# A change to a kernel

A Trainium2 kernel in raw Bass. Each change is traced through the code before it is run; then its result is given, and at the end why.

## The inputs

From the reference program:

~~~python
kernel_name = 'mk_seq_preln_d1_jaxref_r4_8a8dcb'
~~~

The reference program's inputs, by name, type and shape:

~~~text
L0_attn_x: float32 [4, 1024, 512]
L0_attn_Wq: float32 [512, 512]
L0_attn_bq: float32 [512]
L0_attn_Wk: float32 [512, 512]
L0_attn_bk: float32 [512]
L0_attn_Wv: float32 [512, 512]
L0_attn_bv: float32 [512]
L0_attn_Wo: float32 [512, 512]
L0_attn_bo: float32 [512]
L0_ffn_gate_up_packed: int32 [2816, 64]
L0_ffn_gate_up_scales: float16 [4, 2816]
L0_ffn_down_packed: int32 [512, 176]
L0_ffn_down_scales: float16 [11, 512]
~~~

## The kernel

This version passes the check below. Parts that the changes do not touch are left out, as marked.

~~~python
from contextlib import ExitStack
import numpy as np
import concourse.bass as bass
from concourse import mybir
P = 128
BATCH, SEQ, F = 4, 1024, 512
HEADS, HD = 8, 64
PAIRS = HEADS // 2
KT = F // P
ST = SEQ // P
NC = 512
FFN = 1408
FI = FFN // P
GROUPS = F // P
NIB = 8
LN_EPS, RMS_EPS = 1e-5, 1e-6
SCORE_SCALE = HEADS ** -0.5
UNITS = PAIRS * ST * 2
PV_UNITS = 4
LAG = 2
CHUNKS = BATCH * SEQ // NC
# ... lines 22 to 27 left out
class Ring:
    def __init__(self, uses, banks):
        self.number = {u: n for n, u in enumerate(uses)}
        self.bank = {u: n % banks for n, u in enumerate(uses)}
        self.turn = {u: n // banks for n, u in enumerate(uses)}
        self.total = len(uses)
        self.turns = [len(uses[k::banks]) for k in range(banks)]
def attention_schedule(last):
    filler = {g: [] for g in range(UNITS)}
    for i in range(EARLY_V, ST):
        filler[i - EARLY_V].append(("v", i))
    for c in range(UNITS // PV_UNITS - 1):
# ... lines 40 to 52 stand in the diff
            tail.append(("v", i - ST))
        if i >= 2:
# ... lines 55 to 61 stand in the diff
    with ctx:
        ffn_values = nc.dram_tensor("ffn_values", (FI, P, 3 * F), f32, kind="Internal").ap()
        x1_scratch = nc.dram_tensor("x1_scratch", (BATCH * ST, P, F), f32, kind="Internal").ap()
        x_parts_scratch = nc.dram_tensor("x_parts_scratch", (CHUNKS, P, 2, KT, NC), f32, kind="Internal").ap()
        ident = ctx.enter_context(nc.sbuf_tensor("ident", [P, P], f32))
        consts = ctx.enter_context(nc.sbuf_tensor("consts", [P, 2 * P], f32))
        bq_scaled = ctx.enter_context(nc.sbuf_tensor("bq_scaled", [P, PAIRS], f32))
        minus_half = ctx.enter_context(nc.sbuf_tensor("minus_half", [P, 4], f32))
        consts_of = {
            "gu": lambda g, t: consts[:, g * 2 * FI + t:g * 2 * FI + t + 1],
            "down": lambda i, j: consts[:, P + i * KT + j:P + i * KT + j + 1],
            "bk": lambda p: consts[:, P + 96 + p:P + 97 + p],
            "bq": consts[:, P + 64:P + 64 + PAIRS],
        }
        build_prep(nc, gu_packed, gu_scales, d_packed, d_scales, bq, bk, ident, consts, consts_of, bq_scaled,
                   minus_half, ffn_values)
        build_attention(nc, x, Wq, Wk, Wv, bv, Wo, bo, ident, consts_of, bq_scaled, minus_half, x1_scratch,
                        x_parts_scratch)
        build_ffn(nc, x1_scratch, x_parts_scratch, ffn_values, ident, consts_of, minus_half, out)
def build_prep(nc, gu_packed, gu_scales, d_packed, d_scales, bq, bk, ident, consts, consts_of, bq_scaled,
               minus_half, ffn_values):
# ... lines 83 to 87 left out
    SPANS = [(0, HALF_TILES * GW), (HALF_TILES * GW, WORDS)]
    SPAN = max(b - a for a, b in SPANS)
    STEPS = [(s, j) for s in range(len(SPANS)) for j in range(NIB)]
    TILES = [("gu", t) for t in range(2 * FI)] + [("down", i) for i in range(FI)]
    BANKS = 8
    ring = Ring(TILES, BANKS)
    ctx = ExitStack()
    with ctx:
        sb = lambda name, shape, dt: ctx.enter_context(nc.sbuf_tensor(name, shape, dt))
        sem = lambda name: ctx.enter_context(nc.semaphore(name))
# ... lines 98 to 107 left out
        rows = sb("rows", [P, 2, P], f32)
        psum = ctx.enter_context(nc.psum_tensor("prep_psum", [P, BANKS, NC], f32))
# ... lines 110 to 124 left out
        tiles_transposed = sem("tiles_transposed")
        tile_staged = [sem(f"tile_staged{k}") for k in range(BANKS)]
# ... lines 127 to 131 left out
        def staged(kind, n):
            if kind == "down":
                return stage[:, n, 2 * F:3 * F]
            return stage[:, n % FI, (n // FI) * F:(n // FI) * F + F]
        @block.sync
        def _(sp):
# ... lines 138 to 149 left out
            sp.dma_start(rows[64:64 + PAIRS, 1, :], bq.rearrange("(t p) -> t p", p=P)).then_inc(biases_loaded, 16)
            sp.dma_start(rows[96:96 + PAIRS, 1, :], bk.rearrange("(t p) -> t p", p=P)).then_inc(biases_loaded, 16)
            for use in TILES:
                kind, t = use
                i, third = (t, 2) if kind == "down" else (t % FI, t // FI)
                sp.wait_ge(tile_staged[ring.bank[use]], ring.turn[use] + 1)
                sp.dma_start(ffn_values[i][:, third * F:(third + 1) * F], staged(*use)).then_inc(values_stored, 16)
            sp.wait_ge(values_stored, 16 * len(TILES))
        @block.gpsimd
        def _(pool):
            nc.gpsimd.memset(minus_half[:], -0.5)
# ... lines 161 to 164 left out
            for k, (span, j) in enumerate(STEPS):
                n = SPANS[span][1] - SPANS[span][0]
                pool.wait_ge(terms_ready, k + 1)
                pool.wait_ge(first_sum_ready, k + 1)
                nc.gpsimd.tensor_tensor(twice[:, k % 2, 0:n], twice[:, k % 2, 0:n], over6[:, k % 2, 0:n],
# ... lines 170 to 175 stand in the diff
                if k >= 2:
                    act.wait_ge(values_done, k - 1)
                s = k % 2
                nc.scalar.activation(over4[:, s, 0:n], mag[:, s, 0:n], ACT.Relu, bias=-4.0).then_inc(mag_over4_ready, 1)
# ... lines 180 to 190 stand in the diff
                span, j = STEPS[k]
                a, b = SPANS[span]
                if j == 0:
                    dve.wait_ge(packed_loaded[span], 16 if span == 0 else 32)
                nc.vector.tensor_scalar(mag[:, k % 2, 0:b - a], packed[:, a:b], 4 * j, 7,
# ... lines 196 to 201 stand in the diff
            nc.vector.tensor_copy(rows[0:GROUPS * 2 * FI, 0, :], scales16[0:GROUPS * 2 * FI, 0, :])
            nc.vector.tensor_copy(rows[0:FI * KT, 1, :], scales16[0:FI * KT, 1, :]).then_inc(rows_cast, 1)
            codes(0)
            dve.wait_ge(consts_transposed, 1)
            nc.vector.tensor_copy(consts[:], psum[:, 0, 0:2 * P]).then_inc(consts_ready, 1)
            dve.wait_ge(consts_ready, 1)
            nc.vector.tensor_scalar(bq_scaled[:], consts_of["bq"], SCORE_SCALE, None,
                                    ALU.mult).then_inc(consts_ready, 1)
            for k in range(len(STEPS) + 1):
                if k + 1 < len(STEPS):
# ... lines 212 to 215 left out
                if k < len(STEPS):
                    n = SPANS[STEPS[k][0]][1] - SPANS[STEPS[k][0]][0]
                    dve.wait_ge(mag_over4_ready, k + 1)
                    nc.vector.tensor_tensor(twice[:, k % 2, 0:n], mag[:, k % 2, 0:n], over4[:, k % 2, 0:n],
                                            ALU.add).then_inc(first_sum_ready, 1)
                if k:
                    span, j = STEPS[k - 1]
                    n, s = SPANS[span][1] - SPANS[span][0], (k - 1) % 2
# ... lines 224 to 234 stand in the diff
            pe.wait_ge(rows_cast, 1)
            pe.wait_ge(biases_loaded, 32)
            nc.tensor.transpose(psum[:, 0, 0:P], rows[:, 0, :], ident[:])
            nc.tensor.transpose(psum[:, 0, P:2 * P], rows[:, 1, :], ident[:]).then_inc(consts_transposed, 1)
            pe.wait_ge(consts_ready, 1)
            for n, (kind, t) in enumerate(TILES):
                if n == 0:
                    pe.wait_ge(values_done, NIB)
                if n == HALF_TILES:
                    pe.wait_ge(values_done, 2 * NIB)
                if ring.turn[kind, t]:
                    pe.wait_ge(tile_staged[ring.bank[kind, t]], ring.turn[kind, t])
                for q in range(4):
                    at = t * F + q * P if kind == "gu" else 2 * FI * F + q * FFN + t * P
                    last = nc.tensor.transpose(psum[:, ring.bank[kind, t], q * P:(q + 1) * P],
                                               values[:, at:at + P], ident[:])
                last.then_inc(tiles_transposed, 1)
def build_attention(nc, x, Wq, Wk, Wv, bv, Wo, bo, ident, consts_of, bq_scaled, minus_half, x1_scratch,
                    x_parts_scratch):
# ... lines 254 to 256 left out
    PER_PAIR = UNITS // PAIRS
    PV_CHUNKS = UNITS // PV_UNITS
    PV_TOKENS = PV_UNITS // 2 * P
    first = Ring([("xt", i) for i in range(ST)] + [("qk", 0, n) for n in range(4)]
                 + [("v", i) for i in range(EARLY_V)], 2)
    body, last_row = (Ring([u for g in range(UNITS) for u in filler[g]] + [u for u in tail if u[0] != "x1t"], 2)
                      for filler, tail in (schedule, last_schedule))
    assert first.total % 2 == 0 and body.total % 2 == 0
    qk_order = {u: n for n, u in enumerate(u for g in range(UNITS) for u in schedule[0][g] if u[0] == "qk")}
    PROBS = 4
    ctx = ExitStack()
    with ctx:
        sb = lambda name, shape, dt=f32: ctx.enter_context(nc.sbuf_tensor(name, shape, dt))
        sem = lambda name: ctx.enter_context(nc.semaphore(name))
        wq, wk, wv, wo = (sb(n, [P, KT, F]) for n in ("wq", "wk", "wv", "wo"))
        bv_rows, bo_rows = sb("bv_rows", [P, F]), sb("bo_rows", [P, F])
        x_in = sb("x_in", [P, 2, F])
        stats = sb("stats", [P, 2, 6])
# ... lines 275 to 281 stand in the diff
        q_parts = [sb(f"q_parts{n}", [P, 2, SEQ], f32r) for n in range(2)]
        k_high = [sb(f"k_high{n}", [P, 2, SEQ], f32r) for n in range(2)]
        k_low = [sb(f"k_low{n}", [P, 2, SEQ], f32r) for n in range(2)]
        v = sb("v", [P, ST, F])
        neg_max = sb("neg_max", [P, PROBS, 1])
        sums = sb("sums", [P, 2, PV_UNITS])
        recip = sb("recip", [P, 2, PV_UNITS])
        recip_wide = sb("recip_wide", [P, 2, PV_UNITS, HD])
# ... lines 290 to 292 left out
        featsT = sb("featsT", [P, PAIRS, SEQ])
# ... lines 294 to 308 left out
        x1_parts = probs[:, PROBS - 2:, :].bitcast(f32r).rearrange("p s (n k t) -> p s n k t", n=2, k=KT)
# ... lines 310 to 313 left out
        x_loaded = [sem(f"x_loaded{n}") for n in range(2)]
        x_first_loaded = [sem(f"x_first_loaded{n}") for n in range(2)]
# ... lines 316 to 327 left out
        x1_transposed = sem("x1_transposed")
        x1_high_ready = sem("x1_high_ready")
        x1_split = sem("x1_split")
# ... lines 331 to 338 stand in the diff
        scores_done = sem("scores_done")
        max_ready = sem("max_ready")
        exp_done = sem("exp_done")
# ... lines 342 to 347 left out
        general_done = sem("general_done")
        emptied = [sem(f"general_emptied{n}") for n in range(2)]
        block = ctx.enter_context(nc.Block(name="attention"))
        def ring_of(b):
            return first if b is None else last_row if isinstance(b, int) else body
        def done(use, b=None):
            if b is None:
                return first.number[use] + 1
            return b * body.total + (first.total + ring_of(b).number[use] + 1)
        def empty(use, b=None):
            if b is None:
                return first.turn[use] + 1
            return b * body.turns[0] + (first.turns[0] + ring_of(b).turn[use] + 1)
# ... lines 361 to 376 left out
        def _(sp):
            def load_x(i, source, free):
                sp.wait_ge(norm_done, free)
                sp.dma_start(x_in[:, i % 2, :], source).then_inc(x_loaded[i % 2], 16)
# ... lines 381 to 386 left out
            for half in range(2):
                tiles = slice(half * ST // 2, (half + 1) * ST // 2)
                sp.dma_start(x_first[:, tiles, :], x_tiles[tiles].rearrange("t p f -> p t f")
                             ).then_inc(x_first_loaded[half], 16)
# ... lines 391 to 396 left out
            sp.sem_inc(last_row_stored, 1)
            def program(b, filler, tail):
                for i in range(2):
                    sp.dma_start(residual[:, i, :], tile_at(x_tiles, b * ST + i)).then_inc(residual_loaded[i], 16)
                if not isinstance(b, int):
                    for i in range(ST):
                        load_x(i, tile_at(x_tiles, (b + 1) * ST + i), b * ST + (ST + i - 1))
# ... lines 404 to 415 left out
                    sp.wait_ge(stored[n], b * (16 * ST // 2) + 16 * ST // 2)
                    sp.wait_ge(parts_stored[n], b * (32 * ST // 2) + 32 * ST // 2)
                sp.sem_inc(last_row_stored, 1)
# ... lines 419 to 428 stand in the diff
                pool.wait_ge(high_ready, count)
                parts = q_parts[s] if n < 2 else k_high[s]
                low = q_parts[s] if n < 2 else k_low[s]
                for h in range(2):
                    own, other = slice(h * HD, (h + 1) * HD), slice((1 - h) * HD, (2 - h) * HD)
                    for m, rows in enumerate((other,) if n < 2 else (own, other)):
                        nc.gpsimd.tensor_tensor(low[rows, h, tok], qk_full[own, n % 2, :],
                                                parts[own, h, tok].bitcast(f32), ALU.subtract
                                                ).then_inc(low_ready, 1)
                        pool.wait_ge(low_ready, ops_before + ((1 if n < 2 else 2) * h + m + 1))
            def scale_of_x1(i, b):
                s = i % 2
                pool.wait_ge(x1_step, b * (4 * ST) + (4 * i + 4))
                nc.gpsimd.tensor_tensor(x1_rstd[:, s, :], x1_var_eps[:, s, :], minus_half[:, 0:1],
                                        ALU.pow).then_inc(x1_rstd_ready, 1)
                pool.wait_ge(x1_rstd_ready, b * ST + (i + 1))
                nc.gpsimd.tensor_tensor(x1_shift[:, s, :], x1_minus_mean[:, s, :], x1_rstd[:, s, :],
                                        ALU.mult).then_inc(x1_shift_ready, 1)
            for half in range(2):
                tiles = slice(half * ST // 2, (half + 1) * ST // 2)
                pool.wait_ge(first_var_ready, half + 1)
                nc.gpsimd.tensor_tensor(first_rstd[:, tiles], first_var_eps[:, tiles], minus_half[:], ALU.pow
                                        ).then_inc(first_rstd_ready, 1)
            for n in range(4):
                low_parts(("qk", 0, n), n + 1, low_ops(n))
            pool.wait_ge(wo_loaded, 32)
            def program(b, filler, tail):
# ... lines 456 to 462 stand in the diff
                                      b * low_ops(QK_ROW) + low_ops(4 + qk_order[use]))
                for i in range(ST + 1):
                    if i < ST:
                        pool.wait_ge(residual_loaded[i % 2], b * (16 * ST // 2) + 16 * (i // 2 + 1))
                        nc.gpsimd.tensor_tensor(residual[:, i % 2, :], residual[:, i % 2, :], bo_rows[:],
                                                ALU.add).then_inc(residual_ready, 1)
# ... lines 469 to 472 left out
        def _(act):
            def copy_out(use, b=None, split=None):
                kind = use[0]
                bank = ring_of(b).bank[use]
                if kind == "xt":
                    act.wait_ge(general_done, done(use, b))
                    i = use[1]
                    nc.scalar.activation(xnT[:, :, i * P:(i + 1) * P], general_psum[:, bank, :].rearrange(
                        "p (k t) -> p k t", k=KT), ACT.Copy).then_inc(emptied[bank], 1)
                if kind == "qk":
                    _, p, n = use
                    act.wait_ge(general_done, done(use, b))
                    if split is not None:
                        act.wait_ge(low_ready, split)
                    bias, scale = (bq_scaled[:, p:p + 1], SCORE_SCALE) if n < 2 else (consts_of["bk"](p), 1.0)
                    nc.scalar.activation(qk_full[:, n % 2, :], general_psum[:, bank, :], ACT.Identity, bias=bias,
                                         scale=scale).then_inc(emptied[bank], 1)
                if kind == "pv":
                    c = use[1]
                    act.wait_ge(general_done, done(use, b))
                    nc.scalar.activation(recip_cols[:, c % 2, :], general_psum[:, bank, PV_TOKENS:],
                                         ACT.Copy).then_inc(cols_ready, 1)
            def copy_transposed(g, b):
                _, st, h = unit(g)
                c = g // PV_UNITS
                act.wait_ge(transposed, b * (2 * UNITS) + (2 * PROBS + 2 * g + 1))
                nc.scalar.activation(probsT[:, c % 2, 0:4, h, st % 2 * P:(st % 2 + 1) * P],
                                     transpose_psum[:, 0, :].rearrange("p (k t) -> p k t", k=4),
                                     ACT.Copy).then_inc(copied_low, 1)
# ... lines 502 to 505 left out
            def high_x1(i, b):
# ... lines 507 to 511 left out
                nc.scalar.activation(x1_parts[:, i % 2, 0], transpose_psum[:, i % 2, :].rearrange(
                    "p (k t) -> p k t", k=KT), ACT.Copy).then_inc(x1_high_ready, 1)
            act.sem_inc(exp_done, 2)
            act.sem_inc(copied_low, 1)
            for i in range(ST):
                copy_out(("xt", i))
            for n in range(4):
                copy_out(("qk", 0, n), None, low_ops(n - 1) if n >= 2 else None)
            def program(b, filler, tail):
                for g in range(UNITS + LAG):
                    short = g >= UNITS or not filler[g]
                    if g >= LAG and short:
                        copy_transposed(g - LAG, b)
                    if g < UNITS:
                        act.wait_ge(max_ready, b * UNITS + (g + 1))
                        if g == PROBS - 2:
                            act.wait_ge(last_row_stored, b + 1)
                        act.wait_ge(transposed, b * (2 * UNITS) + (2 * g + 2))
                        nc.scalar.activation(probs[:, g % PROBS, :], score_psum[:, g % 2, :], ACT.Exp,
                                             bias=neg_max[:, g % PROBS, :],
                                             accum_out=sums[:, g // PV_UNITS % 2, g % PV_UNITS:g % PV_UNITS + 1],
                                             ).then_inc(exp_done, 1)
                        for use in filler[g]:
                            copy_out(use, b, b * low_ops(QK_ROW) + low_ops(3 + qk_order[use])
# ... lines 536 to 543 stand in the diff
                        normalise_x1(tail[n - 1][1], b)
            batch_rows(act, program)
        @block.vector
        def _(dve):
            def tile_stats(i, loads, tile):
                s = i % 2
                dve.wait_ge(x_loaded[s], loads)
                nc.vector.bn_stats(stats[:, s, :], x_in[:, s, :]).then_inc(stats_step, 1)
                dve.wait_ge(stats_step, tile * 2 + 1)
                dve.sem_inc(stats_seen, 1)
                nc.vector.bn_aggr(mean_var[:, s, :], stats[:, s, :]).then_inc(stats_step, 1)
# ... lines 555 to 568 stand in the diff
                dve.wait_ge(emptied[ring_of(b).bank[use]], empty(use, b))
                high = q_parts[s] if n < 2 else k_high[s]
                for h in range(2):
                    own, other = slice(h * HD, (h + 1) * HD), slice((1 - h) * HD, (2 - h) * HD)
                    for rows in ((own,) if n < 2 else (own, other)):
                        last = nc.vector.tensor_copy(high[rows, h, tok], qk_full[own, n % 2, :])
                last.then_inc(high_ready, 1)
            def copy_out(use, b=None):
                kind, bank = use[0], ring_of(b).bank.get(use)
                if kind == "v":
                    dve.wait_ge(general_done, done(use, b))
                    nc.vector.tensor_tensor(v[:, use[1], :], general_psum[:, bank, :], bv_rows[:],
                                            ALU.add).then_inc(emptied[bank], 1)
                if kind == "pv":
                    c = use[1]
                    p, tok = place(c)
                    dve.wait_ge(cols_ready, b * PV_CHUNKS + (c + 1))
                    nc.vector.tensor_tensor(featsT[:, p, tok], general_psum[:, bank, 0:PV_TOKENS],
                                            recip_cols[:, c % 2, :], ALU.mult).then_inc(emptied[bank], 1)
                if kind == "wo":
                    i = use[1]
                    dve.wait_ge(general_done, done(use, b))
                    dve.wait_ge(residual_ready, b * ST + (i + 1))
                    if i < 2:
                        dve.wait_ge(last_row_stored, b + 1)
                    else:
                        dve.wait_ge(stored[i % 2], b * (16 * ST // 2) + 16 * (i // 2))
                        dve.wait_ge(x1_norm_done, b * ST + (i - 1))
                    nc.vector.tensor_tensor(x1_out[:, i % 2, :], general_psum[:, bank, :], residual[:, i % 2, :],
                                            ALU.add).then_inc(emptied[bank], 1)
                    stats_of_x1(use, b)
                if kind == "x1t":
                    i = use[1]
                    dve.wait_ge(x1_high_ready, b * ST + (i + 1))
                    nc.vector.tensor_tensor(x1_parts[:, i % 2, 1], transpose_psum[:, i % 2, :].rearrange(
                        "p (k t) -> p k t", k=KT), x1_parts[:, i % 2, 0].bitcast(f32), ALU.subtract
                        ).then_inc(x1_split, 1)
            def stats_of_x1(use, b):
# ... lines 607 to 611 left out
                dve.sem_inc(x1_stats_seen, 1)
                nc.vector.bn_aggr(x1_mean_var[:, s, :], x1_stats[:, s, :]).then_inc(x1_step, 1)
                dve.wait_ge(x1_step, before + 2)
                nc.vector.tensor_scalar(x1_var_eps[:, s, :], x1_mean_var[:, s, 1:2], LN_EPS, None,
                                        ALU.add).then_inc(x1_step, 1)
                nc.vector.tensor_scalar(x1_minus_mean[:, s, :], x1_mean_var[:, s, 0:1], -1.0, None,
                                        ALU.mult).then_inc(x1_step, 1)
            def copy_transposed(g, b):
                _, st, h = unit(g)
                c = g // PV_UNITS
                dve.wait_ge(transposed, b * (2 * UNITS) + (2 * PROBS + 2 * g + 2))
# ... lines 623 to 625 left out
                if g % PV_UNITS == PV_UNITS - 1:
                    dve.wait_ge(exp_done, b * UNITS + (2 + g + 1))
                    nc.vector.reciprocal(recip[:, c % 2, :], sums[:, c % 2, :]).then_inc(recip_step, 1)
                    dve.wait_ge(recip_step, b * PV_CHUNKS + (c + 1))
                    nc.vector.tensor_copy(recip_wide[:, c % 2], recip[:, c % 2, :].rearrange(
                        "p (u o) -> p u o", o=1).to_broadcast([P, PV_UNITS, HD])).then_inc(recip_ready, 1)
            dve.sem_inc(copied_high, 1)
            dve.sem_inc(x1_split, 1)
            def first_statistics(half):
                tiles = range(half * ST // 2, (half + 1) * ST // 2)
                span = slice(tiles[0], tiles[-1] + 1)
                dve.wait_ge(x_first_loaded[half], 16)
# ... lines 638 to 643 left out
                nc.vector.tensor_scalar(first_var_eps[:, span], first_mean_var[:, span, 1], LN_EPS, None,
                                        ALU.add).then_inc(first_var_ready, 1)
            def first_normalise(half):
# ... lines 647 to 649 left out
                nc.vector.scalar_tensor_tensor(first_shift[:, span], first_mean_var[:, span, 0], -1.0,
                                               first_rstd[:, span], ALU.mult, ALU.mult).then_inc(first_shift_ready, 1)
                dve.wait_ge(first_shift_ready, half + 1)
                for i in tiles:
                    if i >= 2:
                        dve.wait_ge(general_done, done(("xt", i - 2)))
                    nc.vector.tensor_scalar(xn[:, i % 2, :], x_first[:, i, :], first_rstd[:, i:i + 1],
                                            first_shift[:, i:i + 1], ALU.mult, ALU.add).then_inc(norm_done, 1)
# ... lines 658 to 661 left out
            for n in range(4):
                high_parts(("qk", 0, n))
            dve.wait_ge(wv_loaded, 32)
            for i in range(EARLY_V):
                copy_out(("v", i))
            def program(b, filler, tail):
                for g in range(UNITS + LAG):
                    if g < UNITS:
                        dve.wait_ge(scores_done, b * UNITS + (g + 1))
                        nc.vector.tensor_reduce(neg_max[:, g % PROBS, :], score_psum[:, g % 2, :], AX.X, ALU.max,
                                                negate=True).then_inc(max_ready, 1)
# ... lines 673 to 680 stand in the diff
                        copy_transposed(g - LAG, b)
                    if g < UNITS:
                        for use in filler[g]:
                            if use[0] == "qk":
                                high_parts(use, b)
                for use in tail:
                    copy_out(use, b)
            batch_rows(dve, program)
        @block.tensor
        def _(pe):
            def project(use, b=None):
                ring = ring_of(b)
                bank = ring.bank[use]
                out_bank = general_psum[:, bank, :]
                if b is not None:
                    pe.wait_ge(emptied[bank], b * body.turns[0] + (first.turns[0] + ring.turn[use]))
                elif first.turn[use]:
                    pe.wait_ge(emptied[bank], first.turn[use])
                kind = use[0]
                if kind == "xt":
                    i = use[1]
                    pe.wait_ge(norm_done, (i + 1) if b is None else b * ST + (ST + i + 1))
# ... lines 703 to 705 left out
                elif kind == "qk":
                    _, p, n = use
                    w = wq if n < 2 else wk
                    for k in range(KT):
                        last = nc.tensor.matmul(out_bank, w[:, k, p * P:(p + 1) * P],
                                                xnT[:, k, n % 2 * NC:(n % 2 + 1) * NC], start=k == 0,
                                                stop=k == KT - 1)
                elif kind == "v":
                    i = use[1]
                    for k in range(KT):
                        last = nc.tensor.matmul(out_bank, xnT[:, k, i * P:(i + 1) * P], wv[:, k, :], start=k == 0,
                                                stop=k == KT - 1)
                elif kind == "pv":
                    c = use[1]
                    p, _ = place(c)
                    g = c * PV_UNITS + PV_UNITS - 1
                    pe.wait_ge(copied_low, b * UNITS + (1 + g + 1))
                    pe.wait_ge(copied_high, b * UNITS + (1 + g + 1))
# ... lines 724 to 729 left out
                    for m in range(PV_UNITS // 2):
                        last = nc.tensor.transpose(out_bank[:, PV_TOKENS + m * P:PV_TOKENS + (m + 1) * P],
                                                   recip_wide[:, c % 2, 2 * m:2 * m + 2, :].rearrange(
# ... lines 733 to 739 stand in the diff
                        last = nc.tensor.matmul(out_bank, featsT[:, p, i * P:(i + 1) * P], wo[:, p, :],
                                                start=p == 0, stop=p == PAIRS - 1)
                last.then_inc(general_done, 1)
            def scores(g, b):
# ... lines 744 to 747 left out
                pe.wait_ge(exp_done, b * UNITS + (g + 1))
                for n in range(2):
                    for k_part in (k_high, k_low):
                        last = nc.tensor.matmul(score_psum[:, g % 2, n * NC:(n + 1) * NC],
                                                q_parts[s][:, h, st * P:(st + 1) * P],
                                                k_part[s][:, h, n * NC:(n + 1) * NC], start=k_part is k_high,
                                                stop=k_part is k_low)
                last.then_inc(scores_done, 1)
            def transpose_x1(i, b):
# ... lines 757 to 759 left out
                for k in range(KT):
# ... lines 761 to 763 left out
            def transposes(g, b):
                pe.wait_ge(exp_done, b * UNITS + (2 + g + 1))
                if g == 0:
                    pe.wait_ge(x1_split, b * ST + 1)
                for n, copied in enumerate((copied_low, copied_high)):
                    pe.wait_ge(copied, b * UNITS + (g + 1))
# ... lines 770 to 774 left out
            pe.sem_inc(transposed, 2 * PROBS)
            for i in range(ST):
                project(("xt", i))
            pe.wait_ge(emptied[first.bank["xt", ST - 1]], empty(("xt", ST - 1)))
            pe.wait_ge(wqk_loaded, 32)
            for n in range(4):
                project(("qk", 0, n))
# ... lines 782 to 784 left out
            pe.wait_ge(wo_loaded, 32)
            def program(b, filler, tail):
                for g in range(UNITS + LAG):
# ... lines 788 to 795 stand in the diff
                        transposes(g - LAG, b)
                for use in tail:
                    if use[0] == "x1t":
# ... lines 799 to 802 left out
def ffn_uses():
    gate_up = lambda i: [("gate_up", i, n) for n in range(2 * GROUPS)]
    down = lambda i: [("down", i, j) for j in range(KT)]
    back = [("y", r) for r in range(CT)]
    start = down(0) + [u for i in range(3, AHEAD) for u in gate_up(i) + down(i - 2)]
    start = start[:-KT]
    shared = down(LATE_DOWN) + [u for i in range(AHEAD, FI) for u in gate_up(i) + down(i - 2)]
    first = gate_up(0) + gate_up(1) + gate_up(2) + start
    body = shared + gate_up(0) + down(FI - 2) + gate_up(1) + down(FI - 1) + gate_up(2) + back + start
    last = shared + down(FI - 2) + down(FI - 1) + back
    return first, body, last
def build_ffn(nc, x1_scratch, x_parts_scratch, ffn_values, ident, consts_of, minus_half, out):
    f32, f32r = mybir.dt.float32, mybir.dt.float32r
    ALU, ACT, AX = mybir.AluOpType, mybir.ActivationFunctionType, mybir.AxisListType
    BANKS = 8
    first_uses, body_uses, last_uses = ffn_uses()
    first, body, last_ring = Ring(first_uses, BANKS), Ring(body_uses, BANKS), Ring(last_uses, BANKS)
# ... lines 820 to 823 left out
    with ctx:
        sb = lambda name, shape, dt=f32: ctx.enter_context(nc.sbuf_tensor(name, shape, dt))
        sem = lambda name: ctx.enter_context(nc.semaphore(name))
        w = sb("w", [P, FI, 3 * KT, P], f32r)
        residual = sb("residual2", [P, CT, F])
        x_parts = sb("x_parts", [P, 2, 2, KT, NC], f32r)
# ... lines 830 to 835 left out
        down_part = sb("down_part", [P, SLOTS, KT // 2, NC])
        yT = sb("yT", [P, KT, NC])
        y = sb("y", [P, CT, F])
        square = sb("square", [P, F])
        square_sum = sb("square_sum", [P, CT])
        mean_square = sb("mean_square", [P, CT])
# ... lines 842 to 847 stand in the diff
        emptied = [sem(f"bank_emptied{n}") for n in range(BANKS)]
        gate_sum_ready = sem("gate_sum_ready")
        up_sum_ready = sem("up_sum_ready")
# ... lines 851 to 864 left out
        class Phase:
            def __init__(self, c, ring, chunk):
                self.c, self.ring, self.chunk = c, ring, chunk
            def bank(self, use):
                return self.ring.bank[use]
            def done(self, use):
                return self.total(body.total, first.total) + self.ring.number[use] + 1
# ... lines 872 to 878 left out
            def chunk_of(self, use):
                kind, i = use[0], use[1]
                if self.ring is body and (kind == "gate_up" and i < AHEAD or kind == "down" and i < LATE_DOWN):
                    return self.chunk + 1
                return self.chunk
# ... lines 884 to 899 left out
        def wait_freed(eng, semaphore, i, count):
# ... lines 901 to 907 left out
        def _(sp):
            x1_chunks = x1_scratch.rearrange("(c r) p f -> c p r f", r=CT)
            def chunk_at(c):
                return x1_chunks[c] if isinstance(c, int) else \
                    x1_chunks[bass.ds(c, 1)].rearrange("a p r f -> (a p) r f")
            def load_x(c):
                source = x_parts_scratch[c] if isinstance(c, int) else \
                    x_parts_scratch[bass.ds(c, 1)].rearrange("a p n k t -> (a p) n k t")
                slot = x_parts[:, c] if isinstance(c, int) else \
                    x_parts[:, bass.ds(c % 2, 1)].rearrange("p a n k t -> p (a n) k t")
                sp.dma_start(slot.bitcast(f32), source).then_inc(x_loaded, 16)
            def load_residual(c):
                sp.dma_start(residual[:], chunk_at(c)).then_inc(residual_loaded, 16)
            def store(c):
# ... lines 922 to 924 left out
                sp.wait_ge(out_stored, c * (16 * CT) + 16 * CT)
                sp.sem_inc(y_free, 1)
            def load_w(i):
# ... lines 928 to 943 stand in the diff
            store(BODIES - 1)
            load_residual(BODIES)
            store(BODIES)
        @block.gpsimd
        def _(pool):
            def program(ph, uses):
                for use in uses:
                    kind = use[0]
                    if kind == "gate_up":
                        _, i, n = use
                        s, which = i % SLOTS, n // GROUPS
                        if n % GROUPS == GROUPS - 1:
# ... lines 956 to 958 left out
                            nc.gpsimd.tensor_tensor(gate_up_sum[:, s, which, :], part[:, s, 2 * which, :],
                                                    part[:, s, 2 * which + 1, :], ALU.add
                                                    ).then_inc((gate_sum_ready, up_sum_ready)[which], 1)
                        if ph.ring is body and (i, n) == (5, 2):
                            inverse_rms(ph.chunk)
                    elif kind == "down":
                        _, i, j = use
                        if i and on_gpsimd(j):
                            pool.wait_ge(emptied[ph.bank(use)], emptied_value(ph, use))
                            if i > 1:
                                pool.wait_ge(y_added, added(ph.chunk_of(use), i - 1, j))
# ... lines 970 to 979 left out
        def _(act):
            def program(ph, uses):
                for use in uses:
                    kind, bank = use[0], ph.bank(use)
                    if kind == "gate_up":
                        _, i, n = use
                        s = i % SLOTS
                        if n % 2 == 0:
                            wait_freed(act, gate_sum_ready if n < GROUPS else up_sum_ready, i, ph.tile(use))
                            act.wait_ge(products_done, ph.done(use))
# ... lines 990 to 999 left out
                    elif kind == "down":
                        _, i, j = use
                        if on_gpsimd(j):
                            target = down_slot(i, j) if i else yT[:, j, :]
                            if i > SLOTS and on_gpsimd(j):
                                act.wait_ge(y_added, added(ph.chunk_of(use), i - SLOTS, j))
                            act.wait_ge(products_done, ph.done(use))
# ... lines 1007 to 1010 left out
                    elif kind == "y":
                        r = use[1]
                        act.wait_ge(products_done, ph.done(use))
                        if r == 0:
                            act.wait_ge(y_free, ph.chunk + 1)
                        nc.scalar.activation(y[:, r, :], psum[:, bank, :], ACT.Copy).then_inc(emptied[bank], 1)
# ... lines 1017 to 1027 left out
            def round_h(i, tile):
                act.wait_ge(h_ready, tile + 1)
                nc.scalar.activation(h_high[:, i % SLOTS, :], h[:, i % SLOTS, :],
                                     ACT.Copy).then_inc(h_high_ready, 1)
            phases(act, program)
        @block.vector
        def _(dve):
            def multiply_h(i, tile):
                dve.wait_ge(silu_ready, tile + 1)
                dve.wait_ge(up_sum_ready, tile + 1)
                nc.vector.tensor_tensor(h[:, i % SLOTS, :], silu[:, i % SLOTS, :], gate_up_sum[:, i % SLOTS, 1, :],
                                        ALU.mult).then_inc(h_ready, 1)
# ... lines 1040 to 1048 left out
            def finish(chunk, r):
                dve.wait_ge(inv_rms_ready, chunk + 1)
                dve.wait_ge(residual_loaded, chunk * 16 + 16)
                nc.vector.scalar_tensor_tensor(y[:, r, :], y[:, r, :], inv_rms[:, r:r + 1], residual[:, r, :],
                                               ALU.mult, ALU.add).then_inc(out_ready, 1)
            def program(ph, uses):
                for use in uses:
                    kind, bank = use[0], ph.bank(use)
                    if kind == "gate_up":
# ... lines 1058 to 1060 left out
                        if n % 2:
                            pair = ("gate_up", i, n - 1)
                            dve.wait_ge(emptied[ph.bank(pair)], emptied_value(ph, pair))
                            dve.wait_ge(products_done, ph.done(use))
                            nc.vector.scalar_tensor_tensor(part[:, s, n // 2, :], psum[:, bank, :],
                                                           group_scale(use), part[:, s, n // 2, :], ALU.mult,
                                                           ALU.add).then_inc(emptied[bank], 1)
# ... lines 1068 to 1076 left out
                    elif kind == "down":
                        _, i, j = use
                        if not on_gpsimd(j):
# ... lines 1080 to 1083 left out
                            dve.wait_ge(products_done, ph.done(use))
                            if i == 0:
                                op = nc.vector.tensor_scalar(yT[:, j, :], psum[:, bank, :], scale, None, ALU.mult)
                            else:
                                op = nc.vector.scalar_tensor_tensor(yT[:, j, :], psum[:, bank, :], scale,
                                                                    yT[:, j, :], ALU.mult, ALU.add)
                            op.then_inc(emptied[bank], 1)
                        if j == KT - 1:
                            if ph.ring is last_ring and i == FI - 3:
                                multiply_h(FI - 1, ph.chunk * FI + (FI - 1))
                                low_h(FI - 2, ph.chunk * FI + (FI - 2))
                            elif i < FI - 1 or ph.ring is body:
                                low_h((i + 1) % FI, ph.tile(use) + 1)
                if ph.ring is last_ring:
# ... lines 1098 to 1102 left out
        def _(pe):
            def program(ph, uses):
                for use in uses:
                    kind, bank = use[0], ph.bank(use)
                    if not (ph.ring is first and first.turn[use] == 0):
                        pe.wait_ge(emptied[bank], ph.turn(use))
# ... lines 1109 to 1116 stand in the diff
                            last = nc.tensor.matmul(psum[:, bank, :], w[:, i, which * KT + k, :],
                                                    x_part(ph.chunk_of(use), part, k), start=part == 0,
                                                    stop=part == 1)
                    elif kind == "down":
# ... lines 1121 to 1123 left out
                        for moving in (h_high, h_low):
                            last = nc.tensor.matmul(psum[:, bank, :], w[:, i, 2 * KT + j, :],
                                                    moving[:, i % SLOTS, :], start=moving is h_high,
                                                    stop=moving is h_low)
                    elif kind == "y":
                        r = use[1]
                        if r == 0:
                            for j in range(KT):
# ... lines 1132 to 1136 left out
                        for j in range(KT):
# ... lines 1138 to 1148 left out
def kernel(**inputs):
# ... lines 1150 to 1155 left out
    for name in _INS:
        a = _np.ascontiguousarray(inputs[name])
        arrays[f"in_{name}_dram"] = a
        args.append(nc.dram_tensor(f"in_{name}_dram", a.shape, _mybir.dt.from_np(a.dtype), kind="ExternalInput").ap())
    for i, (shape, dtype) in enumerate(_OUTS):
        dt = _mybir.dt.from_np(_np.dtype(dtype))
        args.append(nc.dram_tensor(f"out_{i}_dram", shape, dt, kind="ExternalOutput").ap())
# ... lines 1163 to 1165 left out
~~~

## The check

Each version is built for the chip and then run in the instruction-level simulator with its race detector on. The run must end, and the outputs must be finite and agree with the reference within bounds. A version can fail by a data race, a semaphore race, a deadlock, NaN or inf, wrong values, a read of memory that it has not written, or a refusal by the build. The simulator fills memory that was never written with NaN and refuses most reads of bytes that still belong to an earlier tile.

## Change 1, to the kernel above

~~~diff
--- before.py
+++ after.py
@@ -40,13 +40,15 @@
         filler[PV_UNITS * c + PV_UNITS + LAG + 1].append(("pv", c))
     per_pair = UNITS // PAIRS
     for p in range(PAIRS - 1 if last else PAIRS):
-        for n, u in enumerate((1, 5, 9, 12) if 0 < p < PAIRS - 1 else (5, 8, 10, 13)):
+        for n, u in enumerate(((5, 8, 10, 13), (1, 5, 9, 12), (1, 4, 7, 10), (0, 5, 9, 13))[p]):
             filler[per_pair * p + u].append(("qk", (p + 1) % PAIRS, n))
     if not last:
         for i in range(ST):
-            filler[per_pair * (PAIRS - 1) - ST // 2 + 1 + i].insert(0, ("xt", i))
-    tail = [("pv", UNITS // PV_UNITS - 1)]
+            filler[stats_unit(i) + 2].insert(0, ("xt", i))
+    tail = []
     for i in range(ST + 2):
+        if i == 2:
+            tail.append(("pv", UNITS // PV_UNITS - 1))
         if i < ST:
             tail.append(("wo", i))
         elif not last:
@@ -55,7 +57,7 @@
             tail.append(("x1t", i - 2))
     return filler, tail
 def stats_unit(i):
-    return UNITS // PAIRS * (PAIRS - 1) - ST // 2 + 1 + i - 2
+    return (41, 42, 43, 44, 45, 47, 48, 50)[i]
 def build(nc, x, Wq, bq, Wk, bk, Wv, bv, Wo, bo, gu_packed, gu_scales, d_packed, d_scales, out):
     f32, f32r, i32, f16 = mybir.dt.float32, mybir.dt.float32r, mybir.dt.int32, mybir.dt.float16
     ctx = ExitStack()
@@ -170,6 +172,11 @@
                                         ALU.add).then_inc(sum_ready, 1)
         @block.scalar
         def _(act):
+            def stage_tile(n):
+                use = TILES[n]
+                act.wait_ge(tiles_transposed, n + 1)
+                nc.scalar.activation(staged(*use), psum[:, ring.bank[use], :],
+                                     ACT.Copy).then_inc(tile_staged[ring.bank[use]], 1)
             for k, (span, j) in enumerate(STEPS):
                 n = SPANS[span][1] - SPANS[span][0]
                 act.wait_ge(codes_ready, k + 1)
@@ -180,11 +187,10 @@
                 nc.scalar.activation(over6[:, s, 0:n], mag[:, s, 0:n], ACT.Relu, bias=-12.0, scale=2.0)
                 nc.scalar.activation(half[:, s, 0:n], sign[:, s, 0:n], ACT.Copy, bias=0.5,
                                      scale=-0.125).then_inc(terms_ready, 1)
-            for n, use in enumerate(TILES):
-                if n % 2 == 0:
-                    act.wait_ge(tiles_transposed, n + 1)
-                    nc.scalar.activation(staged(*use), psum[:, ring.bank[use], :],
-                                         ACT.Copy).then_inc(tile_staged[ring.bank[use]], 1)
+                if k > NIB:
+                    stage_tile(2 * (k - NIB - 1))
+            for n in range(2 * (NIB - 1), len(TILES), 2):
+                stage_tile(n)
         @block.vector
         def _(dve):
             def codes(k):
@@ -196,6 +202,11 @@
                                         ALU.logical_shift_right, ALU.bitwise_and)
                 nc.vector.tensor_scalar(sign[:, k % 2, 0:b - a], packed[:, a:b], 4 * j, 8,
                                         ALU.logical_shift_right, ALU.bitwise_and).then_inc(codes_ready, 1)
+            def stage_tile(n):
+                use = TILES[n]
+                dve.wait_ge(tiles_transposed, n + 1)
+                nc.vector.tensor_copy(staged(*use), psum[:, ring.bank[use], :]).then_inc(
+                    tile_staged[ring.bank[use]], 1)
             nc.vector.memset(rows[:], 0.0).then_inc(rows_zeroed, 1)
             dve.wait_ge(scales_loaded, 32)
             dve.wait_ge(rows_zeroed, 1)
@@ -224,11 +235,10 @@
                     dve.wait_ge(sum_ready, k)
                     nc.vector.tensor_tensor(nibble_view(span, j), twice[:, s, 0:n], half[:, s, 0:n],
                                             ALU.mult).then_inc(values_done, 1)
-            for n, use in enumerate(TILES):
-                if n % 2 == 1:
-                    dve.wait_ge(tiles_transposed, n + 1)
-                    nc.vector.tensor_copy(staged(*use), psum[:, ring.bank[use], :]).then_inc(
-                        tile_staged[ring.bank[use]], 1)
+                if NIB < k < len(STEPS):
+                    stage_tile(2 * (k - NIB - 1) + 1)
+            for n in range(2 * (NIB - 1) + 1, len(TILES), 2):
+                stage_tile(n)
         @block.tensor
         def _(pe):
             pe.wait_ge(ident_ready, 1)
@@ -275,7 +285,6 @@
         mean_var = sb("mean_var", [P, 2, 2])
         var_eps = sb("var_eps", [P, 2, 1])
         rstd = sb("rstd", [P, 2, 1])
-        shift = sb("shift", [P, 2, 1])
         xn = sb("xn", [P, 2, F])
         xnT = sb("xnT", [P, KT, SEQ])
         qk_full = sb("qk_full", [P, 2, NC])
@@ -331,8 +340,7 @@
         residual_ready = sem("residual_ready")
         stats_step, stats_seen = sem("stats_step"), sem("stats_seen")
         var_ready = sem("var_ready")
-        rstd_ready = sem("rstd_ready")
-        shift_ready = sem("shift_ready")
+        rstd_ready, rstd_seen = sem("rstd_ready"), sem("rstd_seen")
         norm_done = sem("norm_done")
         high_ready = sem("high_ready")
         low_ready = sem("low_ready")
@@ -419,10 +427,15 @@
             batch_rows(sp, program)
         @block.gpsimd
         def _(pool):
-            def inverse_std(i, count):
-                pool.wait_ge(var_ready, count)
-                nc.gpsimd.tensor_tensor(rstd[:, i % 2, :], var_eps[:, i % 2, :], minus_half[:, 0:1],
+            def normalise(i, tile):
+                s = i % 2
+                pool.wait_ge(var_ready, tile + 1)
+                nc.gpsimd.tensor_tensor(rstd[:, s, :], var_eps[:, s, :], minus_half[:, 0:1],
                                         ALU.pow).then_inc(rstd_ready, 1)
+                pool.wait_ge(rstd_ready, tile + 1)
+                pool.sem_inc(rstd_seen, 1)
+                nc.gpsimd.tensor_scalar(xn[:, s, :], x_in[:, s, :], mean_var[:, s, 0:1], rstd[:, s, :],
+                                        ALU.subtract, ALU.mult).then_inc(norm_done, 1)
             def low_parts(use, count, ops_before):
                 _, p, n = use
                 s, tok = p % 2, slice(n % 2 * NC, (n % 2 + 1) * NC)
@@ -456,7 +469,7 @@
                 for g in range(UNITS):
                     for i in range(ST):
                         if stats_unit(i) == g and not isinstance(b, int):
-                            inverse_std(i, b * ST + (i + 1))
+                            normalise(i, b * ST + i)
                     for use in filler[g]:
                         if use[0] == "qk":
                             low_parts(use, b * QK_ROW + (4 + qk_order[use] + 1),
@@ -536,8 +549,9 @@
                                      if use[0] == "qk" else None)
                     if g >= LAG and not short:
                         copy_transposed(g - LAG, b)
-                copy_out(tail[0], b)
                 for n, use in enumerate(tail):
+                    if use[0] == "pv":
+                        copy_out(use, b)
                     if use[0] == "x1t":
                         high_x1(use[1], b)
                     if n and tail[n - 1][0] == "wo":
@@ -555,14 +569,6 @@
                 dve.wait_ge(stats_step, tile * 2 + 2)
                 nc.vector.tensor_scalar(var_eps[:, s, :], mean_var[:, s, 1:2], LN_EPS, None,
                                         ALU.add).then_inc(var_ready, 1)
-            def normalise(i, tile):
-                s = i % 2
-                dve.wait_ge(rstd_ready, tile + 1)
-                nc.vector.scalar_tensor_tensor(shift[:, s, :], mean_var[:, s, 0:1], -1.0, rstd[:, s, :], ALU.mult,
-                                               ALU.mult).then_inc(shift_ready, 1)
-                dve.wait_ge(shift_ready, tile + 1)
-                nc.vector.tensor_scalar(xn[:, s, :], x_in[:, s, :], rstd[:, s, :], shift[:, s, :], ALU.mult,
-                                        ALU.add).then_inc(norm_done, 1)
             def high_parts(use, b=None):
                 _, p, n = use
                 s, tok = p % 2, slice(n % 2 * NC, (n % 2 + 1) * NC)
@@ -673,8 +679,6 @@
                         for i in range(ST):
                             if stats_unit(i) == g and not isinstance(b, int):
                                 tile_stats(i, b * (16 * ST // 2) + 16 * (i // 2 + 1), b * ST + i)
-                            if stats_unit(i) + 1 == g and not isinstance(b, int):
-                                normalise(i, b * ST + i)
                         for use in filler[g]:
                             copy_out(use, b)
                     if g >= LAG:
@@ -733,7 +737,7 @@
                                                        "p u d -> p (u d)"), ident[:])
                 elif kind == "wo":
                     i = use[1]
-                    if i == 0:
+                    if i == ST - 2:
                         feats = ("pv", PV_CHUNKS - 1)
                         pe.wait_ge(emptied[ring.bank[feats]], empty(feats, b))
                     for p in range(PAIRS):
@@ -788,8 +792,8 @@
                     if g < UNITS:
                         scores(g, b)
                         for use in filler[g]:
-                            if use == ("qk", 0, 0):
-                                rows = ("xt", ST - 1)
+                            if use in (("qk", 0, 0), ("qk", 0, 1)):
+                                rows = ("xt", (use[2] + 1) * ST // 2 - 1)
                                 pe.wait_ge(emptied[ring_of(b).bank[rows]], empty(rows, b))
                             project(use, b)
                     if g >= LAG:
@@ -842,6 +846,7 @@
         inv_rms = sb("inv_rms", [P, CT])
         psum = ctx.enter_context(nc.psum_tensor("ffn_psum", [P, BANKS, NC], f32))
         w_loaded = [sem(f"w_loaded{i}") for i in range(FI)]
+        x_first_loaded = [sem(f"x_parts_first_loaded{k}") for k in range(KT)]
         x_loaded = sem("x_parts_loaded")
         residual_loaded = sem("residual2_loaded")
         products_done = sem("products_done")
@@ -928,16 +933,17 @@
                 sp.dma_start(w[:, i].rearrange("p k n -> p (k n)").bitcast(f32),
                              ffn_values[i]).then_inc(w_loaded[i], 16)
             load_w(0)
-            load_x(0)
+            for k in range(KT):
+                sp.dma_start(x_parts[:, 0, :, k, :].bitcast(f32), x_parts_scratch[0][:, :, k, :]
+                             ).then_inc(x_first_loaded[k], 16)
             for i in range(1, FI):
                 load_w(i)
             sp.sem_inc(y_free, 1)
             load_residual(0)
-            sp.wait_ge(x_loaded, 16)
             load_x(1)
             with sp.Fori(0, BODIES - 1) as c:
                 sp.wait_ge(products_done, Phase(c, body, c).done(("gate_up", FI - 1, 2 * GROUPS - 1)))
-                sp.wait_ge(x_loaded, c * 16 + 32)
+                sp.wait_ge(x_loaded, c * 16 + 16)
                 load_x(c + 2)
                 store(c)
                 load_residual(c + 1)
@@ -1109,8 +1115,10 @@
                     if kind == "gate_up":
                         _, i, n = use
                         which, k = n // GROUPS, n % GROUPS
-                        if n == 0 and i == 0:
-                            pe.wait_ge(x_loaded, ph.chunk_of(use) * 16 + 16)
+                        if i == 0 and ph.ring is first and n < GROUPS:
+                            pe.wait_ge(x_first_loaded[n], 16)
+                        if i == 0 and ph.ring is body and n == 0:
+                            pe.wait_ge(x_loaded, ph.chunk_of(use) * 16)
                         if n == 0 and not (ph.ring is body and i < AHEAD):
                             pe.wait_ge(w_loaded[i], 16)
                         for part in range(2):
~~~

### Trace

1. The diff in order:
- `attention_schedule`: new units for qk, `xt` at `stats_unit(i) + 2`, last `pv` moved behind `wo` 1 in the tail.
- `stats_unit`: a table of eight units.
- prep scalar and vector: `stage_tile` interleaved with the decode steps (`stage`, prep PSUM, `tile_staged`).
- `shift`, `shift_ready` removed; `rstd_seen` added.
- gpsimd: `inverse_std` becomes `normalise`, writing `xn`; called at `stats_unit(i)`.
- scalar tail: `copy_out` of the `pv` in its new place.
- vector: `normalise` removed, with its call at `stats_unit(i) + 1`.
- tensor: `wo` wait moved to `i == ST - 2`; qk waits for 0 and 1.
- FFN: `x_first_loaded[k]`, x chunk 0 in four DMAs, `x_loaded` counts lowered by 16.

2. Schedule numbers. UNITS = 64, 16 per pair. The qk units are 5,8,10,13; 17,21,25,28; 33,36,39,42; 48,53,57,61. `pv` c stands at 4c + 7, up to 63. Statistics are at 41,42,43,44,45,47,48,50, and `xt` 0 to 7 at 43,44,45,46,47,49,50,52. The last `("qk", 3, n)` at 42 precedes `xt` 0 at 43 on PE, and ACT copies into `xnT` only after `general_done` of that `xt`, so old `xnT` readers are finished. `("qk", 0, 0)` at 48 reads tiles 0 to 3 and waits for `("xt", 3)`; `("qk", 0, 1)` at 53 waits for `("xt", 7)`. The K halves at 57 and 61 follow both. Slot 0 of the q and k parts is last used by pair 2, through unit 47; `high_parts` for pair 0 starts after `scores_done` for unit 48. This closes.

3. Tail: can `wo` 0 read `featsT` before `pv` 12 to 14 have written it? The ring order at the end is `pv` 12, qk, `pv` 13, qk, `pv` 14, `wo` 0, `wo` 1, `pv` 15, `wo` 2. `pv` 14 waits for `pv` 13's bank to be emptied, and `pv` 13 waited for `pv` 12's. `wo` 0 and 1 need `pv` 12; `wo` 2 and 3 need 13. `wo` 1 waits for the bank of `pv` 14, before `wo` 4 and 5. `wo` 6 waits for `pv` 15 explicitly. ACT runs `normalise_x1(0)`, then the `pv` copy, then `normalise_x1(1)`; DVE runs `wo` 0, `wo` 1, `pv`, `wo` 2. `wo` 2 needs norm count 1, given at ACT's n = 1. No cycle is visible. The body ring keeps 56 uses, which is even.

4. Pool `normalise`, operands first. All are SBUF, so PSUM is not involved. `pool.wait_ge(var_ready, tile + 1)` covers `mean_var`, since DVE waited for `stats_step` tile * 2 + 2 before `var_eps`; it also carries the `x_loaded` wait for `x_in`. `rstd` is covered by `rstd_ready`. The cross-core GpSimd hazard is met by that wait too. `load_x(i)` waits for `norm_done` of tile i − 2, so `x_in`, `mean_var` and `var_eps` slots are free when reused.

5. Is the destination `xn[:, s, :]` free? From tile 2 on, its last reader is PE's `xt` i − 2, the transposes in `project`. In the first pass DVE waits `general_done` of `("xt", i - 2)`. In the body neither the old nor the new `normalise` has that wait. The old one ran at `stats_unit(i) + 1` = 44 + i after `scores_done` for unit 44 + i; PE issues `scores(44 + i)` after filler 43 + i, which held `xt` i − 2. The old order therefore came from that extra unit, through the score matmul's completion; the Trainium skill's tensor engine page says matmuls start and complete in program order.

6. New order, trip i = 2. DVE enters `tile_stats(2)` at g = 43 after `scores_done` of b * 64 + 44, which is `scores(43)`. PE's program is `scores(g, b)`, then `for use in filler[g]`. Filler 43 begins with `xt` 0, inserted at 0, so `xt` 0 comes after the increment DVE waited for. DVE runs the statistics before `copy_out` of filler 43. Then `var_ready` releases Pool, which writes `xn[:, 0, :]` for tile 2 while `xt` 0 may still read `xn[:, 0, :]`.

7. Does another path order them? `x_loaded` for tile 2 comes from `load_x(2)`, which waits `norm_done` of b * 8 + 9: tile 0 normalised, not transposed. Earlier Pool work at g = 42 is `low_parts` of `("qk", 3, 3)`, fed by DVE's `high_ready` at unit 42, before `xt` 0. The `rstd_ready` wait is Pool's own, and `rstd_seen` is only incremented. DVE's earlier `copy_transposed(40)` at g = 42 depends on PE's work at unit 42. None reaches `xt` 0 at 43. PE could lag between `scores(43)` and `xt` 0, with Pool already released.

8. Other trips: i = 3 has statistics at 44 and `xt` 1 at 44, the same hole; i = 4 has 45 against `xt` 2 at 45, the same. For i = 5, statistics 47 against `xt` 3 at 46 is ordered; i = 6, 48 against 47, and i = 7, 50 against 49, are ordered as well. Three pairs per non-last batch are unordered write-after-read.

9. Prep: k = 9 to 15 stages tiles 0 to 12 on ACT and 1 to 13 on DVE, and the trailing loops begin at 14 and 15, so each tile is staged once. PE's first half waits `values_done` 8. If HALF_TILES were 13 or less, a tile staged in the loop would wait for step 16 and stall; its definition is left out. Thirty-three tiles' worth of data split in two spans suggests about 16. Whether `stage` shares bytes with the decode buffers is also in omitted lines.

10. FFN: `load_x(1)` gives `x_loaded` 16; body chunk 0 asks (0 + 1) * 16; Fori waits c * 16 + 16 before `load_x(c + 2)`. The first ring waits on `x_first_loaded[n]` for n = 0 to 3, and the later n reuse the same k. The last ring has no `gate_up` 0. These close.

11. The finding is the unordered reuse of `xn` slots for tiles 2, 3 and 4. It does not need a certain schedule for a detector that follows ordering rather than timing. In practice Pool may arrive late and leave correct values, which is the main way this could go unnoticed. The forecast is a data race between PE's `xt` transposes and Pool's `normalise` write.

Verdict before the run: it fails with a data race (chance of passing: 14 in 100).

### Result

The version failed with a data race.

~~~text
RaceCondition: Single-core race (core 0)
WRITE(xn) without proper synchronization with prior op READ(xn) which is PE instruction #929, but this WRITE is only synchronized with PE instructions through #928.
Prior Instruction I-5880 :  PE Matmult wait:S[norm_done]>=R[PE_tmp_5877] out=[dt.float32@general_psum_set+512:[[1024, 128], [1, 128]]] in=[dt.float32@ident_set:[[128, 128], [1, 128]], dt.float32@xn_set:[[1024, 128], [1, 128]]] start_tensor_calc=True stop_tensor_calc=True is_transpose=True tile_size=(128, 128) tile_position=(0, 0) 
Current Instruction I-1234 :  PL TensorScalarPtr out=[dt.float32@xn_set:[[1024, 128], [1, 512]]] in=[dt.float32@x_in_set:[[1024, 128], [1, 512]], dt.float32@mean_var_set:[[4, 128], [1, 1]], dt.float32@rstd_set:[[2, 128], [1, 1]]] op0=AluOpType.subtract reverse0=False op1=AluOpType.mult reverse1=False apply_transpose=False is_tensor_scalar_addr=False is_scalar_tensor_tensor=False is_tensor_tensor_scan=False negate_second_output=False  update:S[norm_done]++1
~~~

## Trying a fix

Steps 5 to 7 found it. The READ, PE #929, is an `xt` transpose behind `norm_done`; Pool I-1234 writes `xn_set` at offset 0, slot 0. PE ordering through #928 fits step 6's `scores(43)` before `xt` 0. `normalise` lacks a wait on `general_done` of tile i - 2.

~~~diff
--- before.py
+++ after.py
@@ -470,4 +470,6 @@
                     for i in range(ST):
                         if stats_unit(i) == g and not isinstance(b, int):
+                            if i >= 2:
+                                pool.wait_ge(general_done, done(("xt", i - 2), b))
                             normalise(i, b * ST + i)
                     for use in filler[g]:
~~~

The `general_done` wait puts each body write of `xn` behind the last transpose of `xt` i - 2, tiles 3 and 4 included. For i = 2, 3 and 4 that `xt` sits in the same unit, but it needs only bank copies by ACT and DVE and an earlier `norm_done`, none of which waits for the blocked Pool work, so no cycle appears. The risk is a later fault in the tail or the FFN that this race hid. Chance of passing: 84 in 100.

The patched version failed with a data race.

~~~text
RaceCondition: Serialization hazard (Pool instruction with Q7 core 4 writing SBUF partitions 64-79 then Pool instruction with Q7 core 0 writing SBUF partitions 64-79): the earlier instruction is Pool instruction #88 and engine Pool is only synchronized with Pool instructions through #87 when the current instruction issues; two Q7 cores both reading, or both writing, the same 16 SBUF partitions at the same time can corrupt data and hang the Pool engine (seen on trn2 hardware). Make the Pool engine wait for the earlier instruction's completion before it issues the current one.
Earlier instruction:
[cut]
~~~

### A second try, on top of the first

The `xn` race no longer shows; another fault that it hid does. The message is cut after "Earlier instruction:", so neither instruction is named. The earlier one, Pool #88, has core 4 on partitions 64-79, as a 128-partition write has; the later has core 0 there, so it starts at partition 64. That is likely `normalise(6)` writing `xn`, then `low_parts` of `("qk", 0, 0)`: the change put both into unit 48, and h = 0 with n < 2 writes `other`, 64 to 128, first. `high_ready` comes through `xt` 3 and 4, not tile 6's `norm_done`. Pool has to wait for its own write. Behind every `normalise` the wait also covers tile 1 before `("qk", 3, 3)` in unit 42. With the first pass's eight, the count is b * ST + (ST + i + 1), as PE uses.

~~~diff
--- before.py
+++ after.py
@@ -473,4 +473,5 @@
                                 pool.wait_ge(general_done, done(("xt", i - 2), b))
                             normalise(i, b * ST + i)
+                            pool.wait_ge(norm_done, b * ST + (ST + i + 1))
                     for use in filler[g]:
                         if use[0] == "qk":
~~~

Pool itself issued the counted increment one instruction earlier, so the wait ends and closes no cycle. After it, no 128-partition write or read of `normalise` is open when `low_parts` starts at partition 64. `low_parts` already waits behind each of its own operations, which covers the reverse order. Later `norm_done` increments come after the wait. The cut message leaves the pair inferred, and the tail and FFN may still hide a fault. Chance of passing: 85 in 100.

The patched version passed the check.

The pass shows both waits together close both faults; the first wait alone failed, the second alone was not run, and no chip ran this version. The patch cures them, giving up Pool's overlap across these waits. A wait inside `low_parts` could serve the second. The first forecast's "each body write" is too wide: `if i >= 2` skips tiles 0 and 1. Its "only" misses `pe.wait_ge(exp_done, b * UNITS + (g + 1))` in `scores`. The second pair remains inferred.

## Why change 1 failed

The first rule, from the race message and the code: a rewrite has to be ordered after the old read. In the passing kernel DVE wrote `xn` at `stats_unit(i) + 1` = 44 + i, after scores issued behind `xt` i − 2 in unit 43 + i. The Trainium skill's architecture page calls unsynchronised access between engines a real hazard, so on a chip `xt` 0 could read tile 2's values if PE lags.

The second rule, from the second message: two Q7 cores may not both read, or both write, the same 16 partitions at once, and cores are counted from an operand's start partition. The Trainium skill's GPSIMD page says that consecutive Pool instructions are no barrier between cores.

Before the change the wide write of `xn` was on DVE. Pool's `pow` had released it, and that `xn` write preceded the `xt` copies which `("qk", 0, 0)` awaited, up to `xt` 7. The change moved the wide write to Pool and cut that wait to `xt` 3.

The trace in hindsight. The forecast was right about the first fault, and missed a second one. Step 6 decided the first: filler 43 starts with `xt` 0, issued after the increment DVE waits for; step 7 ruled out another path. Step 4 called the cross-core hazard met, but looked only at the two operations inside `normalise`, not at the `low_parts` that follows it. Recounted and sound: qk units, `xt` units 43 to 52, the load count b * 8 + 9, and the three open pairs in step 8. Step 9 rested on a guess at `HALF_TILES` and on left-out lines for `stage`; the patched version keeps those lines, so both doubts are settled for the check. The tail and FFN closures of steps 3 and 10 also stand there. Step 3's ring order holds for the body alone: the last row has no `qk` between the last `pv` uses, so there `pv` 14 waits for the bank of `pv` 12, `wo` 0 for that of `pv` 13 and `wo` 1 for that of `pv` 14, which, with the explicit wait of `wo` 6 for `pv` 15, still orders every read of `featsT`.

To carry over. When a producer moves to another engine or to an earlier unit, recheck each double-buffered slot's last reader against the increment that releases the new write. An increment issued before that reader on the same queue does not cover it. On Pool, also check the moved instruction against its new neighbours: where operands that start at different partitions put two cores on the same partitions, both reading or both writing, a completion wait or an explicit drain is needed between them.
